# A change to a kernel

A Trainium2 kernel in raw Bass. Each change is traced through the code before it is run; then its result is given, and at the end why.

## The inputs

From the reference program:

~~~python
kernel_name = 'mk_conv_seq_d2_conv_nhwc128_r2_6e53fd'
~~~

The reference program's inputs, by name, type and shape:

~~~text
x: float32 [1, 256, 256, 64]
L0_conv_mask: float32 [1, 256, 256]
L0_conv_ln_w: float32 [64]
L0_conv_ln_b: float32 [64]
L0_conv_W_ap: float32 [64, 64]
L0_conv_b_ap: float32 [64]
L0_conv_W_ag: float32 [64, 64]
L0_conv_b_ag: float32 [64]
L0_conv_W_bp: float32 [64, 64]
L0_conv_b_bp: float32 [64]
L0_conv_W_bg: float32 [64, 64]
L0_conv_b_bg: float32 [64]
L0_conv_W_z: float32 [64, 64]
L0_conv_b_z: float32 [64]
L1_conv_ln1_w: float32 [64]
L1_conv_ln1_b: float32 [64]
L1_conv_left1: float32 [64, 64]
L1_conv_left2: float32 [64, 64]
L1_conv_right1: float32 [64, 64]
L1_conv_right2: float32 [64, 64]
L1_conv_ln2_w: float32 [64]
L1_conv_ln2_b: float32 [64]
L1_conv_out_w: float32 [64, 64]
L1_conv_gate: float32 [64, 64]
~~~

## The kernel

This version passes the check below. Parts that the changes do not touch are left out, as marked.

~~~python
from contextlib import ExitStack
import concourse.bass as bass
from concourse import mybir
F32 = mybir.dt.float32
BF16 = mybir.dt.bfloat16
ALU = mybir.AluOpType
ACT = mybir.ActivationFunctionType
P = 128
C = 64
N = 256
HALVES = N // P
EPS = 1e-5
ROOT_C = C ** 0.5
NEWTON = -0.375 ** 0.5
GUESS = 520673632.0
I32 = mybir.dt.int32
COLS = 8
STEPS = P // COLS
GRP = 16
GROUPS = P // GRP
CHUNKS = HALVES * GROUPS
CG = 8
GROUPS_C = C // CG
RING = 4
CHUNK_RING = 4
STAGED = 4
START = 4
def after(n):
    return START + 1 + n
QUADRANTS = [("z", 0, 0), ("z", 1, 0), ("z", 0, 1), ("z", 1, 1),
             ("x", 0, 0), ("x", 1, 0), ("x", 1, 1), ("x", 0, 1),
             ("p", 1, 1), ("p", 1, 0), ("p", 0, 0), ("p", 0, 1)]
X_BASE, P_BASE, LAST_BASE, M_END = 4 * STEPS, 8 * STEPS, 11 * STEPS, 12 * STEPS
def step(m):
    kind, rh, ch = QUADRANTS[m // STEPS]
    return kind, rh, ch, COLS * (m % STEPS)
def chunk_of(k):
    gens = [(0, "rhs", "col", 0), (0, "lhs", "row", 0), (0, "lhs", "row", 1), (0, "rhs", "col", 1)]
    if k < 4 * CHUNKS:
        layer, op, kind, half = gens[k // CHUNKS]
        i = k % CHUNKS
    elif k < 6 * CHUNKS:
        layer, op, kind, half = 1, ("lhs", "rhs")[k % 2], "row", 1
        i = (k - 4 * CHUNKS) // 2
    else:
        layer, op, kind, half = 1, ("rhs", "lhs")[k // CHUNKS - 6], "row", 0
        i = k % CHUNKS
    return layer, op, kind, half, i % GROUPS, i // GROUPS
DIRECT = 2 * CHUNKS
K_END = 8 * CHUNKS
LOAD_OF = {}
# ... lines 52 to 58 left out
FIRST_OF = {}
LAST_OF = {}
# ... lines 61 to 63 left out
NEEDS = [2 * CHUNKS, 3 * CHUNKS, 4 * CHUNKS, 4 * CHUNKS, 6 * CHUNKS, 7 * CHUNKS, 8 * CHUNKS, 8 * CHUNKS]
RESTORED = {3: "lhs", 7: "rhs"}
UNITS = 2 * GROUPS_C
Z_LAGS = dict(load=-2, stats=0, centre=1, norm=2, high=2, low=3, turn_x=3, xt=4,
              col=4, store=5, project=4, gates=5, make=6)
X_LAGS = dict(turn=0, turn_out=0, mix=1, load=1, add=2, keep=3, stats=3, root=3, centre=4,
              norm=4, high=4, low=5, turn_x=6, xt=6, store=7, project=0, gates=0, make=1)
P_LAGS = dict(stats=0, root=0, centre=0, norm=1, turn=1, turn_out=2, mix=2, spread=-1,
              gate=1, gate_out=3, scale=3, load=3, residual=4, store=5, gate_load=-3, project=0, gates=1, make=1)
LATE_Z_LAGS = dict(Z_LAGS, turn_x=4, xt=5, col=5, store=6)
LAGS = {
# ... lines 75 to 89 left out
    def tick(phase, m=None, halves=(), unit=None, spill=None):
        ticks.append((phase, m, tuple(halves), unit, spill))
    def contraction(q, steps={}, spills={}):
        for u in range(UNITS):
            tick("z in contraction", steps.get(u), unit=(q, u), spill=spills.get(u))
# ... lines 95 to 129 left out
Z_HALF, Z_LATE = 52, 56
OTHERS_AT = 5
ACT_LOADS = 3
OTHERS_GAP = 3
OTHERS_DONE = OTHERS_AT + 4 * OTHERS_GAP
TICKS = schedule()
T_END = len(TICKS)
def due_stages():
    steps, halves, of_half = {}, {}, {}
    for t, (phase, m, hs, _, _) in enumerate(TICKS):
        for stage, lag in LAGS.get(phase, {}).items():
            if stage in ("project", "gates", "make"):
                for h in hs:
                    halves.setdefault((stage, t + lag), []).append(h)
                    of_half[(stage, h)] = t + lag
            elif m is not None:
                steps.setdefault((stage, t + lag), []).append(m)
                of_half[(stage, "step", m)] = t + lag
    return steps, halves, of_half
DUE_STEPS, DUE_HALVES, TICK_OF = due_stages()
# ... lines 150 to 154 left out
def due(stage, t, kinds="zxp"):
    return [m for m in DUE_STEPS.get((stage, t), []) if step(m)[0] in kinds]
def due_halves(stage, t):
    return DUE_HALVES.get((stage, t), [])
def unit_at(t):
    return TICKS[t][3] if 0 <= t < T_END else None
POOL_MASKS = 3 * C // 4
MASK_FIRST = 22
def pool_masks_at(t):
    return range(max(0, t - MASK_FIRST), min(POOL_MASKS, t - MASK_FIRST + 1))
VECTOR_MASKS = {0: ("lhs", 1, 2), 1: ("lhs", 0, 2), 2: ("rhs", 0, 2)}
def together(h):
    return 4 * CHUNKS <= h // 2 < 6 * CHUNKS
def ring_before(n):
    return n - CHUNK_RING
def ring_uses(n):
    return (n - DIRECT) // CHUNK_RING + 1
def by_rows(m):
    return step(m)[0] == "x" or step(m)[1] == 1
def rows_through(m):
    return sum(by_rows(n) for n in range(m + 1))
def source_of(n):
    layer, _, kind, half, _, other = chunk_of(FIRST_OF[n])
    rh, ch = (half, other) if kind == "row" else (other, half)
    return QUADRANTS.index(("z" if layer == 0 else "x", rh, ch))
def load_tick(n):
    stored = TICK_OF[("store", "step", STEPS * (source_of(n) + 1) - 1)]
    if n < DIRECT + CHUNK_RING:
        return max(stored, TICK_OF[("store", "step", Z_LATE - 1)])
    free = TICK_OF[("project", 2 * LAST_OF[ring_before(n)] + 1)]
    return max(stored, free)
LOADS_AT = {}
for _n in sorted(FIRST_OF):
    LOADS_AT.setdefault(load_tick(_n), []).append(_n)
def count_groups():
    groups, before = 0, {}
    for _, _, halves, unit, _ in TICKS:
        for h in halves:
            before[h] = groups
        if unit and unit[1] % 2:
            groups += 1
    return before
GROUPS_BEFORE = count_groups()
def first_after_contraction(h):
    return GROUPS_BEFORE[h] != GROUPS_BEFORE.get(h - 2, 0)
def centre_on_pool(m):
    return m < P_BASE or m >= LAST_BASE
def by_newton(m):
    return m < X_BASE or m >= LAST_BASE
def newton_pair(m):
    return m // 2 if m < X_BASE else (m - LAST_BASE + X_BASE) // 2
def steps_of_pair(pair):
    m = 2 * pair
    return (m, m + 1) if m < X_BASE else (m - X_BASE + LAST_BASE, m - X_BASE + LAST_BASE + 1)
def low_on_pool(m):
    return m < X_BASE and m % 2 == 1 or X_BASE + 3 * STEPS <= m < P_BASE
LOWERED = [sum(low_on_pool(n) == low_on_pool(m) for n in range(m + 1)) for m in range(P_BASE)]
CENTRED = []
for _m in range(M_END):
    CENTRED.append(sum(centre_on_pool(n) == centre_on_pool(_m) for n in range(_m + 1)))
def triangle_layers(nc, x, mask, ln_w, ln_b, W_ap, b_ap, W_ag, b_ag, W_bp, b_bp, W_bg, b_bg,
# ... lines 216 to 218 left out
    xt_dram = [nc.dram_tensor(f"xt{n}", [HALVES, P, GROUPS, N, GRP], BF16).ap() for n in range(2)]
    xcol_dram = nc.dram_tensor("xcol", [HALVES, P, P, P], BF16).ap()
    x1_dram = nc.dram_tensor("x1", [N, N, C], F32).ap()
    spill_dram = [nc.dram_tensor(f"spill{n}", [P, HALVES, C, P], F32).ap() for n in range(2)]
    with ExitStack() as ctx:
        def sb(name, shape, dt=F32):
            return ctx.enter_context(nc.sbuf_tensor(name, shape, dt))
        def sem(name):
            return ctx.enter_context(nc.semaphore(name))
# ... lines 228 to 231 left out
        def quadrant(q):
            if q == 3:
                return lhs_0.rearrange("p (c b n) -> p c b n", c=C, b=2)
            if q == 7:
                return quad_0.rearrange("p (g j c) -> p j g c", g=GROUPS_C, c=CG)
            return (quad_0 if q < 4 else lhs_0).rearrange("p (j c) -> p j c", c=C)
        def operand_of(layer, op, kh):
            if layer == 1 and op == "lhs" and kh == 0:
                return quad_0.rearrange("p (c j) -> p c j", j=P)
            return operand[op][:, kh]
        chunk = sb("chunk", [P, CHUNK_RING, P * GRP], BF16)
        staged = sb("staged", [P, STAGED - 1, P * COLS], BF16)
# ... lines 244 to 249 left out
        gt = split[:, :, :, :, :].bitcast(F32).rearrange("p b t a c -> p b t (a c)")
# ... lines 251 to 259 left out
        ident = sb("ident", [P, P])
# ... lines 261 to 269 left out
        ln2 = sb("ln2", [P, 2])
        c_eps = sb("c_eps", [P, COLS])
        minus_half = sb("minus_half", [P, COLS])
        banks = [ctx.enter_context(nc.psum_tensor(f"bank{n}", [P, 2, 512], F32)) for n in range(2)]
        ps_t = ctx.enter_context(nc.psum_tensor("ps_t", [P, COLS // 2, P], F32))
        ps_w = ctx.enter_context(nc.psum_tensor("ps_w", [P, COLS, C], F32))
# ... lines 276 to 278 left out
        ps_x = ctx.enter_context(nc.psum_tensor("ps_x", [P, 2, COLS, P], BF16))
# ... lines 280 to 305 left out
        contracted, quad_done = sem("contracted"), sem("quad_done")
        turned, turned_out = sem("turned"), sem("turned_out")
        mixed, added = sem("mixed"), sem("added")
        gate_mm, gate_sig, scaled, summed = (sem("gate_mm"), sem("gate_sig"), sem("scaled"),
                                             sem("summed"))
        def low_by(m):
            if m < 0:
                return low_v, START
            return low_p if low_on_pool(m) else low_v, START + LOWERED[m]
        def centred_by(m):
            if m < 0:
                return centred_v, START
            return centred_p if centre_on_pool(m) else centred_v, START + CENTRED[m]
        def newton_of(pair):
            return newton_p if 2 * pair < X_BASE else newton_b
        normed_p = ps_t[:, :, :].rearrange("p n (a c) -> p (n a) c", c=C)
        NORMED_P = OTHERS_DONE + 2
        def normed_of(m):
            if NORMED_P <= m < X_BASE and not low_on_pool(m):
                return normed_p
            return xc[:, m % 2]
        def root_of(m):
            if by_newton(m):
                return newton_of(newton_pair(m))[:, 2 + m // 2 % 2, m % 2]
            return rstd[:, m % 2]
        scratch = quad[:, :, :].rearrange("p j c -> p (j c)")
        at = [0]
        def temp(rows, width):
            at[0] += width
            assert at[0] <= P * C
            return scratch[0:rows, at[0] - width:at[0]]
        resident = {q: memory.bitcast(BF16).rearrange("p (g j r) -> p g j r", g=GROUPS, j=P)
                    for q, memory in ((0, operand["lhs"][:, 1].rearrange("p c j -> p (c j)")), (2, scratch))}
        cols_staged = [opair[:, :, :].rearrange("p n k -> p (n k)").bitcast(BF16)]
        cols_staged += [staged[:, n] for n in range(STAGED - 1)]
        OWN_STAGED = Z_LATE
        def sig_both(s):
            return sig[:, s].rearrange("p c t -> p (c t)").rearrange("p (o c t) -> p o c t", o=2, c=C)
        def col_buffer(m):
            if m < OWN_STAGED:
                return chunk[:, (m // 2) % 2, P * COLS * (m % 2):P * COLS * (m % 2 + 1)]
            return cols_staged[(m - OWN_STAGED) % STAGED]
        sets = [
            (w_lhs[0], W_ag, W_ap, b_ag, b_ap, 0), (w_rhs[0], W_bg, W_bp, b_bg, b_bp, 0),
            (w_lhs[1], right1, right2, None, None, 1), (w_rhs[1], left1, left2, None, None, 1),
            (w_gate, gate, None, None, None, 1),
        ]
        raw = [temp(C, C if s[2] is None else 2 * C) for s in sets]
        scaled_w = [temp(C, C if s[2] is None else 2 * C) for s in sets]
        bias_row = [temp(1, 2 * C) if s[3] is not None else None for s in sets]
        norm_w = [temp(C, 1) for _ in range(2)]
        norm_b = [temp(C, 1) for _ in range(2)]
        fold = temp(C, P)
        put_bias = [temp(C, P) for _ in range(2)]
        bz = temp(P, C)
        bz_rest = [temp(P, C) for _ in range(2)]
        bz_part = [temp(P, C // 2).bitcast(BF16) for _ in range(3)]
        prep_ps = [ps_t[:, 0], banks[0][:, 1, 0:2 * C], ps_t[:, 1], ps_t[:, 2], ps_t[:, 3]]
        PAIRED = X_BASE + 2 * STEPS + 1
        opair_2 = masks[:, 0].rearrange("p h n -> p (h n)").rearrange("p (n k) -> p n k", k=P)
        def opair_of(m):
            return opair_2 if PAIRED <= m < P_BASE and m % 2 else opair[:, :, :]
        def pairs_of_buffers(m):
            return 2 if PAIRED <= m < P_BASE else 1
        def gchunk_of(w):
            return gchunk if w < CHUNKS else chunk[:, w % 2]
        def column(v):
            return v.rearrange("(c a) -> c a", a=1)
        def row(v):
            return v.rearrange("(a c) -> a c", a=1)
        def set_loads(n):
            dst, wg, wv, bg, bv, layer = sets[n]
            todo = [(raw[n][:, 0:C], wg)]
            if wv is not None:
                todo.append((raw[n][:, C:2 * C], wv))
            if bg is not None:
                todo += [(bias_row[n][:, 0:C], row(bg)), (bias_row[n][:, C:2 * C], row(bv))]
            return todo
        def norm_loads(n):
            w, b = ((ln_w, ln_b), (ln1_w, ln1_b))[n]
            return [(norm_w[n], column(w)), (norm_b[n], column(b))]
        FIRST_SET, OTHER_SETS = 1, (0, 2, 3, 4)
        first_loads = set_loads(FIRST_SET) + norm_loads(0)
        loads = [(mask_kj[:, :, :], mask[0].rearrange("(h p) j -> p h j", p=P))]
        loads += set_loads(0) + norm_loads(1)
        act_loads = set_loads(2) + set_loads(3) + set_loads(4)
        for n, v in enumerate((ln2_w, ln2_b)):
            act_loads += [(ln2[h * C:(h + 1) * C, n:n + 1], column(v)) for h in range(2)]
        act_loads.append((bz, row(b_z).broadcast_to([P, C])))
        loads_diag = [(w_out[n][h * C:(h + 1) * C, h * C:(h + 1) * C], w)
# ... lines 396 to 398 left out
        FIRST_LOADED = 16 * len(first_loads)
        LOADED = 16 * (len(loads) + len(act_loads) + len(sp_loads) + len(loads_diag))
        def by_group(columns):
            return columns.rearrange("p (g j r) -> p j g r", g=GROUPS, r=GRP)
        def by_vector(columns):
            return columns.rearrange("p (j g r) -> p j g r", g=GROUPS, r=GRP)
        block = ctx.enter_context(nc.Block())
        @block.sync
        def _(sp):
            for s in x_stored:
                sp.sem_inc(s, 16)
            def load_x(m):
                kind, rh, ch, c0 = step(m)
                sp.wait_ge(*centred_by(m - RING))
                if m - RING >= X_BASE:
                    sp.wait_ge(x_stored[m % RING], 16 * ((m - RING - X_BASE) // RING + 2))
                if m == P_BASE:
                    for n in range(RING):
                        sp.wait_ge(x_stored[n], 16 * (4 * STEPS // RING + 1))
                src = x1_dram if kind == "p" else x3
                sp.dma_start(xin[:, m % RING], src[rh * P:(rh + 1) * P, ch * P + c0:ch * P + c0 + COLS, :]
                             ).then_inc(x_landed[m % RING], 16)
            def load_chunk(n):
# ... lines 422 to 442 left out
            def load_gate(m):
                _, rh, ch, c0 = step(m)
                w = (m - P_BASE) // 2
                if w == 0:
                    for b in range(2):
                        sp.wait_ge(xt_stored[b], 16 * (rows_through(P_BASE - 1) // 4))
                if w == CHUNKS:
                    sp.wait_ge(projected, after(2 * K_END - 1))
                sp.wait_ge(gate_spread, after(w - 1 if w < CHUNKS else w - 2))
                sp.dma_start(gchunk_of(w).rearrange("p (g j r) -> p g j r", g=GROUPS, r=GRP),
                             xt_dram[1][rh, :, :, ch * P + c0:ch * P + c0 + GRP, :]
                             ).then_inc(gchunk_landed[w % 2], 16)
            def store_x(m):
                _, rh, ch, c0 = step(m)
                sp.wait_ge(added, after(m - X_BASE))
                sp.dma_start(x1_dram[rh * P:(rh + 1) * P, ch * P + c0:ch * P + c0 + COLS, :],
                             xin[:, m % RING]).then_inc(x_stored[m % RING], 16)
            def store_xt(m):
                kind, rh, ch, c0 = step(m)
                pair = m // 2
                sp.wait_ge(xt_done, after(m))
                sp.dma_start(xt_dram[kind == "x"][rh, :, :, ch * P + c0 - COLS:ch * P + c0 + COLS, :],
                             xt[:, pair % 2]).then_inc(xt_stored[pair % 2], 16)
            def store_cols(m):
                _, rh, _, c0 = step(m)
                sp.wait_ge(col_done, after(m))
                sp.dma_start(xcol_dram[rh, :, c0:c0 + COLS, :],
                             col_buffer(m).rearrange("p (j r) -> p j r", r=P)
                             ).then_inc(col_stored[m % 4], 16)
            def store_out(m):
                _, rh, ch, c0 = step(m)
                sp.wait_ge(summed, after(m - P_BASE))
                sp.dma_start(out3[rh * P:(rh + 1) * P, ch * P + c0:ch * P + c0 + COLS, :],
                             xin[:, m % RING]).then_inc(x_stored[m % RING], 16)
            def spill(layer, kh, part):
                if layer == 0:
                    if kh == 0:
                        sp.wait_ge(masked_p, 2 * C // 4 + C // 16 * (part + 1))
                    else:
                        sp.wait_ge(masked_v, UNITS // 4 * (part + 1))
                else:
                    sp.wait_ge(made, after(2 * (NEEDS[4] - (0 if kh else CHUNKS)) - 1))
                cs = slice(C // 4 * part, C // 4 * (part + 1))
                sp.dma_start(spill_dram[layer][:, kh, cs, :],
                             operand["lhs" if layer == 0 else "rhs"][:, kh, cs, :]
                             ).then_inc(spilled[layer][kh], 16)
            def restore(layer, group):
                q = 2 if layer == 0 else 6
                if group == 0:
                    for kh in range(HALVES):
                        sp.wait_ge(spilled[layer][kh], 16 * 4)
                sp.wait_ge(contracted, after(GROUPS_C * q + group))
                cs = slice(CG * group, CG * (group + 1))
                sp.dma_start(operand["lhs" if layer == 0 else "rhs"][:, :, cs, :],
                             spill_dram[layer][:, :, cs, :]).then_inc(restored[group], 16)
            for m in range(RING):
                load_x(m)
            for t in range(T_END):
# ... lines 501 to 503 left out
                if t == 1:
                    for dst, src in loads + sp_loads:
                        sp.dma_start(dst, src).then_inc(loaded, 16)
                if t == 3:
                    sp.wait_ge(zeroed, 1)
                    for dst, src in loads_diag:
                        sp.dma_start(dst, src).then_inc(loaded, 16)
                for m in due("keep", t):
                    store_x(m)
# ... lines 513 to 532 left out
        def _(pool):
            g = nc.gpsimd
            for s in (centred_p, low_p, summed, var_done, rooted):
                pool.sem_inc(s, START)
            g.memset(ident[:, :], 0.0).then_inc(idents, 1)
            for w in (*w_out, w_pairs):
                last = g.memset(w[:, :], 0.0)
# ... lines 540 to 547 left out
            def link(ins):
                chain[0] += 1
                ins.then_inc(prep_p, 1)
                pool.wait_ge(prep_p, chain[0])
# ... lines 552 to 562 left out
            def prepare_bias(n):
                if n == 0:
                    pool.wait_ge(loaded, LOADED)
                if n % 2 == 0:
                    link(g.tensor_copy(bz_part[n // 2], bz if n == 0 else bz_rest[n // 2 - 1]))
                else:
                    link(g.tensor_tensor(bz_rest[n // 2], bz if n == 1 else bz_rest[0], bz_part[n // 2],
                                         ALU.subtract))
                if n == 4:
                    for i in range(3):
                        last = g.tensor_copy(bz_rows[32 * i:32 * i + 1, :], bz_part[i][32 * i:32 * i + 1, :])
                    link(last)
            def mask_operand(n):
                kh, c = n // (C // 4) % 2, 4 * (n % (C // 4))
                op, table = ("rhs", mask_kj) if n < 2 * C // 4 else ("lhs", mask_ki)
                if n == 0:
                    pool.wait_ge(masks_turned, 1)
                if c == 0:
                    pool.wait_ge(made, after(CHUNKS * (n // (C // 4) + 1) - 1))
                part = operand[op][:, kh, c:c + 4, :]
                g.tensor_tensor(part, part, table[:, kh, 0:P].unsqueeze(1).broadcast_to([P, 4, P]),
                                ALU.mult).then_inc(masked_p, 1)
            def root(m):
                if m - 2 >= X_BASE:
                    pool.wait_ge(normed, after(m - 2))
                pool.wait_ge(stats_done, after(m))
                g.tensor_tensor(var[:, m % 2], stats[:, m % 4, :, 2], c_eps[:, :], ALU.add).then_inc(var_done, 1)
                pool.wait_ge(var_done, after(m - X_BASE))
                g.tensor_tensor(rstd[:, m % 2], var[:, m % 2], minus_half[:, :], ALU.pow
                                ).then_inc(rooted, 1)
# ... lines 593 to 609 left out
            def low(m):
                h = m % 2
                pool.wait_ge(high_done, after(m))
                g.tensor_tensor(split[:, h, :, 1, 1:], xc[:, h, :, 1:], split[:, h, :, 0, 1:],
                                ALU.subtract).then_inc(low_p, 1)
            def add_residual(m):
                pool.wait_ge(scaled, after(m - P_BASE))
                pool.wait_ge(x_landed[m % RING], 16 * (m // RING + 1))
                g.tensor_tensor(xin[:, m % RING], xin[:, m % RING], gt[:, m % 2], ALU.add
                                ).then_inc(summed, 1)
# ... lines 620 to 636 left out
        def _(act):
# ... lines 638 to 641 left out
            for dst, src in first_loads:
                act.dma_start(dst, src).then_inc(first_loaded, 16)
            act.wait_ge(idents, 3)
            a.activation(sig[0:1, 0, 0, 0:1], ident[0:1, 0:1], ACT.Sigmoid)
            for dst, src in act_loads:
                act.dma_start(dst, src).then_inc(loaded, 16)
            def prepare_first():
                act.wait_ge(prep_p, 1)
                act.wait_ge(first_loaded, FIRST_LOADED)
                a.activation(put_bias[0][:, 0:1], norm_b[0], ACT.Copy)
                a.activation(scaled_w[FIRST_SET], raw[FIRST_SET], ACT.Copy, scale=norm_w[0]).then_inc(prep_a, 1)
            def keep_first():
                act.wait_ge(prep_pe, 1)
                a.activation(sets[FIRST_SET][0][:, 0, :], prep_ps[FIRST_SET], ACT.Copy).then_inc(prep_a, 1)
            def prepare_other(i):
                n = OTHER_SETS[i]
                if i == 0:
                    act.wait_ge(loaded, LOADED)
                    a.activation(put_bias[1][:, 0:1], norm_b[1], ACT.Copy)
                    a.activation(ln2[:, 0:1], ln2[:, 0:1], ACT.Copy, scale=ROOT_C)
                a.activation(scaled_w[n], raw[n], ACT.Copy, scale=norm_w[sets[n][5]]).then_inc(scaled_a, 1)
            def keep_other(i):
                n = OTHER_SETS[i]
                act.wait_ge(prep_pe, 2 + i)
                w = C if sets[n][2] is None else 2 * C
                a.activation(sets[n][0][:, 0, :], prep_ps[n][:, 0:w], ACT.Copy).then_inc(kept_a, 1)
            def keep_masks():
                act.wait_ge(prep_pe, 2 + len(OTHER_SETS))
                a.activation(mask_ki[:, 0, :], ps_t[:, 0:2, :].rearrange("p a b -> p (a b)"), ACT.Copy)
                a.activation(mask_ki[:, 1, :], ps_t[:, 2:4, :].rearrange("p a b -> p (a b)"), ACT.Copy
                             ).then_inc(masks_turned, 1)
            def gates(h):
                s = h % 2
                act.wait_ge(projected, after(h))
                act.wait_ge(made, after(h - 2))
                if together(h):
                    v = banks[s][:, :, :].rearrange("p b (t o c) -> p o c (b t)", o=2, c=2 * C)
                    a.activation(sig_both(s), v[:, :, 0:C, :], ACT.Sigmoid).then_inc(gated, 1)
                    return
                v = banks[s][:, :, :].rearrange("p b (t c) -> p c (b t)", c=2 * C)
                a.activation(sig[:, s], v[:, 0:C, :], ACT.Sigmoid).then_inc(gated, 1)
            def high(m):
                h = m % 2
                act.wait_ge(normed, after(m))
                act.wait_ge(x_turned, after(m - 2))
                a.activation(split[:, h, :, 0, 1:], normed_of(m)[:, :, 1:], ACT.Copy
                             ).then_inc(high_done, 1)
            def turn_out(m):
                o = m - X_BASE
                act.wait_ge(turned, after(o))
                act.wait_ge(mixed, after(o - pairs_of_buffers(m)))
                if o == 0:
                    act.wait_ge(col_stored[OWN_STAGED % 4], 16 * STEPS // 2)
                if m == PAIRED:
                    act.wait_ge(masked_v, 3 * UNITS)
                if m < P_BASE:
                    a.activation(opair_of(m), ps_t[:, :, :], ACT.Copy).then_inc(turned_out, 1)
                else:
                    a.activation(opair_of(m), ps_t[:, :, :], ACT.Identity, scale=ln2[:, 0:1],
                                 bias=ln2[:, 1:2]).then_inc(turned_out, 1)
            def xt_out(m):
                h, pair, q, c0 = m % 2, m // 2, m // STEPS, step(m)[3]
                n = (rows_through(m) - 1) // 2
                act.wait_ge(x_turned, after(m))
                if m == 2 * STEPS:
                    act.wait_ge(ready, 1 + len(OTHER_SETS))
                if q in resident:
                    dst = resident[q][:, :, c0:c0 + COLS, :]
                else:
                    dst = xt[:, pair % 2, :, COLS * h:COLS * (h + 1), :]
                    if n >= 2:
                        act.wait_ge(xt_stored[pair % 2], 16 * (n // 2))
                a.activation(dst.rearrange("p g j r -> p j g r"),
                             ps_x[:, h].rearrange("p j (g r) -> p j g r", r=GRP), ACT.Copy
                             ).then_inc(xt_done, 1)
            def col_out(m):
                act.wait_ge(x_turned, after(m))
                if m >= OWN_STAGED:
                    if m - STAGED >= OWN_STAGED:
                        act.wait_ge(col_stored[m % 4], 16 * ((m - STAGED - 2 * STEPS) // 4 + 1))
                elif m - 4 >= 2 * STEPS:
                    act.wait_ge(col_stored[m % 4], 16 * ((m - 4 - 2 * STEPS) // 4 + 1))
                else:
                    act.wait_ge(projected, after(m - 4))
                a.activation(col_buffer(m).rearrange("p (j r) -> p j r", r=P), ps_x[:, m % 2], ACT.Copy
                             ).then_inc(col_done, 1)
            def gate_out(m):
                n, h = m - P_BASE, m % 2
                act.wait_ge(gate_mm, after(n))
                act.wait_ge(summed, after(n - 2))
                if n < 2:
                    act.wait_ge(x_turned, after(P_BASE - 1))
                a.activation(gt[:, h], ps_g[h], ACT.Sigmoid).then_inc(gate_sig, 1)
            def spread_gate(m):
                w = (m - P_BASE) // 2
                act.wait_ge(gchunk_landed[w % 2], 16 * (w // 2 + 1))
                act.wait_ge(gate_mm, after(2 * w - 3))
                if w == 1:
                    act.wait_ge(mixed, after(4 * STEPS - 1))
                a.activation(by_vector(gspread[w % 2]), by_group(gchunk_of(w)), ACT.Copy).then_inc(gate_spread, 1)
            def fill_quadrant(e):
                q, n = e // GROUPS_C, e % GROUPS_C
                if q == 4 and n == 0:
                    act.wait_ge(turned, after(4 * STEPS - 1))
                if q in (5, 6) and n == 0:
                    act.wait_ge(*centred_by(P_BASE + (q - 4) * STEPS - 1))
                    act.wait_ge(*centred_by(P_BASE + (q - 4) * STEPS - 2))
                act.wait_ge(contracted, after(e))
                src = banks[n % 2][:, :, :].rearrange("p b (c j) -> p (b c) j", j=P)
                if q == 3:
                    dst = quadrant(3)[:, n * CG:(n + 1) * CG]
                    src = src.rearrange("p c (n b) -> p c b n", b=2)
                else:
                    dst = quadrant(7)[:, :, n] if q == 7 else quadrant(q)[:, :, n * CG:(n + 1) * CG]
                    src = src.rearrange("p c j -> p j c")
                a.activation(dst, src, ACT.Copy).then_inc(quad_done, 1)
            for t in range(T_END):
                unit = unit_at(t - 1)
# ... lines 760 to 794 left out
        def _(dve):
# ... lines 796 to 801 left out
            dve.wait_ge(idents, 3)
            v.tensor_copy(ident_b[:, :], ident[:, :]).then_inc(basics, 1)
            def keep_first():
                w = sets[FIRST_SET][0]
                dve.wait_ge(prep_a, 2)
                v.tensor_tensor(w[:, 1, :], prep_ps[FIRST_SET], w[:, 0, :], ALU.subtract).then_inc(ready, 1)
            def keep_other(i):
                n = OTHER_SETS[i]
                w = C if sets[n][2] is None else 2 * C
                dve.wait_ge(kept_a, i + 1)
                if i == len(OTHER_SETS) - 1:
                    dve.wait_ge(prep_p, 9)
                v.tensor_tensor(sets[n][0][:, 1, :], prep_ps[n][:, 0:w], sets[n][0][:, 0, :],
                                ALU.subtract).then_inc(ready, 1)
            def make(h):
# ... lines 817 to 840 left out
                ps = banks[s][:, :, :].rearrange("p b (t c) -> p c (b t)", c=2 * C)
                v.tensor_tensor(dst, ps[:, C:2 * C, :], sig[:, s], ALU.mult).then_inc(made, 1)
            def mask_unit(q, u):
                op, low_kh, high_kh = VECTOR_MASKS[q]
                table, half = (mask_ki, P * (q == 1)) if op == "lhs" else (mask_kj, P)
                dve.wait_ge(made, after(2 * NEEDS[q] - 1))
                dve.wait_ge(masks_turned, 1)
                part = operand[op][:, low_kh:high_kh, CG // 2 * u:CG // 2 * (u + 1), :]
                v.tensor_tensor(part, part, table[:, low_kh:high_kh, half:half + P].unsqueeze(2).broadcast_to(
                    [P, high_kh - low_kh, CG // 2, P]), ALU.mult).then_inc(masked_v, 1)
            def statistics(m):
                kind, _, _, c0 = step(m)
# ... lines 853 to 862 left out
                if kind == "p":
                    dve.wait_ge(quad_done, after(GROUPS_C * (5 + (m - P_BASE) // STEPS) - 1))
                for c in range(0, COLS, 2):
                    if c:
# ... lines 867 to 876 left out
            def root(pair, n):
# ... lines 878 to 880 left out
                if n == 0:
                    dve.wait_ge(rooted_z, after(pair - 1))
                    dve.wait_ge(stats_done, after(steps_of_pair(pair)[1]))
                    if 2 * pair == X_BASE:
                        dve.wait_ge(quad_done, after(8 * GROUPS_C - 1))
                    v.tensor_scalar(minus_var, stats[:, 2 * (pair % 2):2 * (pair % 2) + 2, :, 2],
                                    C * EPS, NEWTON, ALU.add, ALU.mult).then_inc(newton, 1)
                if n == 1:
                    dve.wait_ge(newton, count + 1)
                    v.tensor_scalar(guess[:, :, :].bitcast(I32), minus_var.bitcast(I32), -0.5, GUESS, ALU.mult, ALU.add
                                    ).then_inc(newton, 1)
                if n in (2, 7):
                    dve.wait_ge(newton, count + n)
                    v.tensor_tensor(term, minus_var, guess[:, :, :], ALU.mult).then_inc(newton, 1)
                if n == 3:
                    dve.wait_ge(newton, count + 3)
                    v.tensor_tensor(square[:, :, :], term, guess[:, :, :], ALU.mult).then_inc(newton, 1)
                if n == 4:
                    dve.wait_ge(newton, count + 4)
                    v.tensor_tensor(term, term, guess[:, :, :], ALU.mult).then_inc(newton, 1)
                if n == 5:
                    dve.wait_ge(newton, count + 5)
# ... lines 903 to 908 left out
                if n == 8:
                    dve.wait_ge(newton, count + 8)
                    v.scalar_tensor_tensor(term, term, -0.5 / NEWTON, guess[:, :, :], ALU.mult, ALU.mult
                                           ).then_inc(newton, 1)
                if n == 9:
                    dve.wait_ge(newton, count + 9)
                    dve.wait_ge(normed, after(steps_of_pair(pair)[0] - 3))
                    v.scalar_tensor_tensor(result, term, 1.5, guess[:, :, :], ALU.add, ALU.mult
                                           ).then_inc(rooted_z, 1)
            def root_in_gap():
                if unfinished:
                    pair, n = unfinished.pop()
                    root(pair, n)
                    if n < 9:
                        unfinished.append((pair, n + 1))
            def add(m):
                dve.wait_ge(mixed, after(m - X_BASE))
                dve.wait_ge(x_landed[m % RING], 16 * (m // RING + 1))
                v.tensor_tensor(xin[:, m % RING], xin[:, m % RING], ps_w[:, :, :], ALU.add
                                ).then_inc(added, 1)
            def centre(m):
                kind, _, _, c0 = step(m)
                h = m % 2
                if m - 2 >= P_BASE:
                    dve.wait_ge(turned, after(m - X_BASE - 2))
                else:
                    dve.wait_ge(*low_by(m - 2))
                dve.wait_ge(stats_done, after(m))
                src, lo = (quadrant(4)[:, c0:c0 + COLS], 0) if kind == "p" else (xin[:, m % RING], 1)
                v.tensor_tensor(xc[:, h, :, lo:], src[:, :, lo:],
                                stats[:, m % 4, :, 1:2].broadcast_to([P, COLS, C - lo]),
                                ALU.subtract).then_inc(centred_v, 1)
            def normalise(m):
                h, lo = m % 2, 0 if m >= P_BASE else 1
                if NORMED_P <= m < NORMED_P + 2:
                    dve.wait_ge(masks_turned, 1)
                dve.wait_ge(*centred_by(m))
                dve.wait_ge(*((rooted_z, after(newton_pair(m))) if by_newton(m) else (rooted, after(m - X_BASE))))
                v.tensor_tensor(normed_of(m)[:, :, lo:], xc[:, h, :, lo:],
                                root_of(m).unsqueeze(2).broadcast_to([P, COLS, C - lo]),
                                ALU.mult).then_inc(normed, 1)
            def low(m):
                h = m % 2
                dve.wait_ge(high_done, after(m))
                v.tensor_tensor(split[:, h, :, 1, 1:], normed_of(m)[:, :, 1:], split[:, h, :, 0, 1:],
                                ALU.subtract).then_inc(low_v, 1)
            def scale(m):
                n, h = m - P_BASE, m % 2
                dve.wait_ge(gate_sig, after(n))
                dve.wait_ge(mixed, after(m - X_BASE))
                v.tensor_tensor(gt[:, h], ps_w[:, :, :], gt[:, h], ALU.mult).then_inc(scaled, 1)
            for t in range(T_END):
                halves = due_halves("make", t)
                begun_earlier = [pair for pair, n in unfinished]
                root_in_gap()
                unit = unit_at(t)
                if unit and unit[0] in VECTOR_MASKS and 0 < unit[1] < UNITS - 1:
                    mask_unit(unit[0], unit[1] + 1)
                    root_in_gap()
                for h in halves[:-1]:
                    make(h)
                    root_in_gap()
                for m in due("stats", t):
                    statistics(m)
                    while unfinished:
                        root_in_gap()
                    if by_newton(m) and m % 2:
                        unfinished.append((newton_pair(m), 0))
                        root_in_gap()
                for h in halves[-1:]:
                    make(h)
                    root_in_gap()
                if unit and unit[0] in VECTOR_MASKS and unit[1] == 0:
                    mask_unit(*unit)
                    root_in_gap()
                    mask_unit(unit[0], 1)
                    root_in_gap()
                for m in due("scale", t):
                    scale(m)
                    root_in_gap()
                for m in due("norm", t, "p"):
                    while unfinished and by_newton(m) and unfinished[0][0] == newton_pair(m):
                        root_in_gap()
                    normalise(m)
# ... lines 993 to 997 left out
                for m in due("norm", t, "z"):
                    while unfinished and unfinished[0][0] == m // 2:
                        root_in_gap()
                    normalise(m)
# ... lines 1002 to 1020 left out
        def _(pe):
# ... lines 1022 to 1025 left out
            def prepare(n):
                w = C if sets[n][2] is None else 2 * C
                dst = prep_ps[n][:, 0:w]
                mm(dst, fold, scaled_w[n], start=True, stop=False)
                last = mm(dst, put_bias[sets[n][5]], raw[n], start=False, stop=sets[n][3] is None)
                if sets[n][3] is not None:
                    last = mm(dst, ident[0:1, :], bias_row[n], start=False, stop=True)
                return last
            def prepare_first():
                pe.wait_ge(prep_p, 3)
                pe.wait_ge(prep_a, 1)
                pe.wait_ge(first_loaded, FIRST_LOADED)
                prepare(FIRST_SET).then_inc(prep_pe, 1)
            def prepare_other(i):
                pe.wait_ge(scaled_a, i + 1)
                if i == 0:
                    pe.wait_ge(loaded, LOADED)
                else:
                    pe.wait_ge(ready, 1 + i)
                prepare(OTHER_SETS[i]).then_inc(prep_pe, 1)
            def turn_masks():
                pe.wait_ge(ready, 1 + len(OTHER_SETS))
                for kh in range(HALVES):
                    for ih in range(HALVES):
                        last = nc.tensor.transpose(ps_t[:, 2 * kh + ih, :],
                                                   mask_kj[:, ih, kh * P:(kh + 1) * P], ident[:, :])
                last.then_inc(prep_pe, 1)
            def project(h):
# ... lines 1054 to 1070 left out
                if first_after_contraction(h):
                    pe.wait_ge(quad_done, after(GROUPS_BEFORE[h] - 2 + s))
                if together(h):
                    ps = banks[s][:, :, :].rearrange("p b (t c) -> p (b t) c", c=4 * C)
                    for n in range(COLS // 2):
                        vec = h % 4 * (COLS // 2) + n
                        x_vec = buf.rearrange("p (j r) -> p j r", r=GRP)[:, :, vec]
                        mm(ps[:, n, :], x_vec, w_both[:, 0].rearrange("p o c -> p (o c)"), start=True, stop=False)
                        last = mm(ps[:, n, :], x_vec, w_both[:, 1].rearrange("p o c -> p (o c)"),
                                  start=False, stop=True)
                    last.then_inc(projected, 1)
                    return
                w = (w_lhs if op == "lhs" else w_rhs)[layer]
                ps = banks[s][:, :, :].rearrange("p b (t c) -> p (b t) c", c=2 * C)
                for n in range(COLS):
                    vec = COLS * s + n
# ... lines 1087 to 1090 left out
                    else:
                        x_vec = buf.rearrange("p (j r) -> p j r", r=P)[:, vec, :]
                    mm(ps[:, n, :], x_vec, w[:, 0, :], start=True, stop=False)
                    last = mm(ps[:, n, :], x_vec, w[:, 1, :], start=False, stop=True)
                last.then_inc(projected, 1)
            def contract(q, u):
                e, part = GROUPS_C * q + u // 2, u % 2
                if u == 0:
                    pe.wait_ge(made, after(2 * NEEDS[q] - 1))
                if q == 0:
                    pe.wait_ge(masked_p, 2 * C // 4 + u + 1)
                if q in VECTOR_MASKS:
                    pe.wait_ge(masked_v, UNITS * q + u + 1)
                if part == 0:
                    if q in RESTORED:
                        pe.wait_ge(restored[u // 2], 16 * (1 + q // 4))
                    pe.wait_ge(quad_done, after(e - 2))
                bank = banks[(u // 2) % 2][:, :, :].rearrange("p b (c j) -> p (b c) j", j=P)
                for n in range(CG // 2 * part, CG // 2 * (part + 1)):
                    c = u // 2 * CG + n
                    for kh in range(HALVES):
                        last = mm(bank[:, n], operand_of(q // 4, "lhs", kh)[:, c, :], operand["rhs"][:, kh, c, :],
                                  start=kh == 0, stop=kh == HALVES - 1)
                if part == 1:
                    last.then_inc(contracted, 1)
            def turn(m):
                o, c0 = m - X_BASE, step(m)[3]
                pe.wait_ge(turned_out, after(o - 1))
                if o == 0:
                    pe.wait_ge(*low_by(X_BASE - 2))
                if m < P_BASE:
                    pe.wait_ge(quad_done, after(GROUPS_C * (o // STEPS + 1) - 1))
                    if o < 3 * STEPS:
                        src = quadrant(0)[:, c0:c0 + COLS].rearrange("p (a b) c -> p a (b c)", b=2)
                    else:
                        src = quadrant(3)[:, :, :, c0 // 2:c0 // 2 + COLS // 2].rearrange("p c b n -> p n (c b)")
                else:
                    pe.wait_ge(normed, after(m))
                    src = xc[:, m % 2].rearrange("p (a b) c -> p a (b c)", b=2)
                for n in range(COLS // 2):
                    last = nc.tensor.transpose(ps_t[:, n, :], src[:, n], ident[:, :])
                last.then_inc(turned, 1)
            def mix(m):
                o = m - X_BASE
                pe.wait_ge(turned_out, after(o))
                pe.wait_ge(added, after(min(o - 1, 4 * STEPS - 1)))
                if m < P_BASE:
                    if o == 0:
                        pe.wait_ge(normed, after(X_BASE - 1))
                    layer, w = 0, w_out[0] if o < 3 * STEPS else w_pairs
                    mm(ps_w[:, :, :], ones_b[:, :],
                       bz_rows[:, :].unsqueeze(1).broadcast_to([P, COLS, C]), start=True, stop=True)
                else:
                    layer, w = 1, w_out[1]
                    pe.wait_ge(scaled, after(m - P_BASE - 1))
                for n in range(COLS // 2):
                    last = mm(ps_w[:, 2 * n:2 * n + 2, :], opair_of(m)[:, n, :], w[:, :],
                              start=layer == 1, stop=True,
                              skip_group_check=layer == 0)
                last.then_inc(mixed, 1)
            def turn_x(m):
                h = m % 2
                pe.wait_ge(*low_by(m))
                pe.wait_ge(xt_done, after(m - 2))
                pe.wait_ge(col_done, after(min(m - 2, X_BASE - 1)))
                for n in range(COLS):
                    last = nc.tensor.transpose(ps_x[:, h, n, :],
                                               split[:, h, n].rearrange("p a c -> p (a c)"),
                                               ident_b[:, :])
                last.then_inc(x_turned, 1)
            def gate_product(m):
                n, h = m - P_BASE, m % 2
                if n < 2:
                    pe.wait_ge(xt_done, after(P_BASE - 1))
                pe.wait_ge(gate_spread, after(n // 2))
                pe.wait_ge(gate_sig, after(n - 2))
                for c in range(COLS):
                    x_vec = gspread[(n // 2) % 2].rearrange("p (j r) -> p j r", r=P)[:, COLS * h + c, :]
                    mm(ps_g[h][:, c, :], x_vec, w_gate[:, 0, :], start=True, stop=False)
                    last = mm(ps_g[h][:, c, :], x_vec, w_gate[:, 1, :], start=False, stop=True)
                last.then_inc(gate_mm, 1)
            for t in range(T_END):
                unit = unit_at(t)
                if unit and unit[0] in VECTOR_MASKS:
                    contract(*unit)
                for m in due("turn_x", t):
                    turn_x(m)
                for m in due("gate", t):
                    gate_product(m)
                if unit and unit[0] not in VECTOR_MASKS:
                    contract(*unit)
                for h in due_halves("project", t):
# ... lines 1183 to 1196 left out
_INS = ['x', 'L0_conv_mask', 'L0_conv_ln_w', 'L0_conv_ln_b', 'L0_conv_W_ap', 'L0_conv_b_ap',
# ... lines 1198 to 1201 left out
_OUTS = [((1, 256, 256, 64), 'float32')]
def kernel(**inputs):
# ... lines 1204 to 1209 left out
    for name in _INS:
        a = _np.ascontiguousarray(inputs[name])
        arrays[f"in_{name}_dram"] = a
        args.append(nc.dram_tensor(f"in_{name}_dram", a.shape, _mybir.dt.from_np(a.dtype), kind="ExternalInput").ap())
    for i, (shape, dtype) in enumerate(_OUTS):
        dt = _mybir.dt.from_np(_np.dtype(dtype))
        args.append(nc.dram_tensor(f"out_{i}_dram", shape, dt, kind="ExternalOutput").ap())
# ... lines 1217 to 1221 left out
~~~

## The check

Each version is built for the chip and then run in the instruction-level simulator with its race detector on. The run must end, and the outputs must be finite and agree with the reference within bounds. A version can fail by a data race, a semaphore race, a deadlock, NaN or inf, wrong values, a read of memory that it has not written, or a refusal by the build. The simulator fills memory that was never written with NaN and refuses most reads of bytes that still belong to an earlier tile.

## Change 1, to the kernel above

~~~diff
--- before.py
+++ after.py
@@ -364,9 +364,19 @@
         PAIRED = X_BASE + 2 * STEPS + 1
         opair_2 = masks[:, 0].rearrange("p h n -> p (h n)").rearrange("p (n k) -> p n k", k=P)
         def opair_of(m):
+            if m >= LAST_BASE and m % 2:
+                return opair_3
             return opair_2 if PAIRED <= m < P_BASE and m % 2 else opair[:, :, :]
         def pairs_of_buffers(m):
-            return 2 if PAIRED <= m < P_BASE else 1
+            return 2 if PAIRED <= m < P_BASE or m > LAST_BASE else 1
+        opair_3 = staged[:, 0].bitcast(F32).rearrange("p (n k) -> p n k", k=P)
+        ps_w_pairs = ps_w[:, :, :].rearrange("p (n a) c -> p n (a c)", a=2)
+        def turned_in(m):
+            return ps_w_pairs if m >= LAST_BASE and m % 2 else ps_t[:, :, :]
+        def mixed_in(m):
+            if m < LAST_BASE:
+                return ps_w[:, :, :].rearrange("p (n a) c -> p n a c", a=2)
+            return banks[1][:, :, 0:P * 2].rearrange("p a (n c) -> p n a c", c=C)
         def gchunk_of(w):
             return gchunk if w < CHUNKS else chunk[:, w % 2]
         def column(v):
@@ -697,7 +707,7 @@
                 if m < P_BASE:
                     a.activation(opair_of(m), ps_t[:, :, :], ACT.Copy).then_inc(turned_out, 1)
                 else:
-                    a.activation(opair_of(m), ps_t[:, :, :], ACT.Identity, scale=ln2[:, 0:1],
+                    a.activation(opair_of(m), turned_in(m), ACT.Identity, scale=ln2[:, 0:1],
                                  bias=ln2[:, 1:2]).then_inc(turned_out, 1)
             def xt_out(m):
                 h, pair, q, c0 = m % 2, m // 2, m // STEPS, step(m)[3]
@@ -956,7 +966,8 @@
                 n, h = m - P_BASE, m % 2
                 dve.wait_ge(gate_sig, after(n))
                 dve.wait_ge(mixed, after(m - X_BASE))
-                v.tensor_tensor(gt[:, h], ps_w[:, :, :], gt[:, h], ALU.mult).then_inc(scaled, 1)
+                v.tensor_tensor(gt[:, h].rearrange("p (n a) c -> p n a c", a=2), mixed_in(m),
+                                gt[:, h].rearrange("p (n a) c -> p n a c", a=2), ALU.mult).then_inc(scaled, 1)
             for t in range(T_END):
                 halves = due_halves("make", t)
                 begun_earlier = [pair for pair, n in unfinished]
@@ -1115,7 +1126,9 @@
                     last.then_inc(contracted, 1)
             def turn(m):
                 o, c0 = m - X_BASE, step(m)[3]
-                pe.wait_ge(turned_out, after(o - 1))
+                pe.wait_ge(turned_out, after(o - 2 if m > LAST_BASE else o - 1))
+                if m == LAST_BASE + 1:
+                    pe.wait_ge(scaled, after(m - 2 - P_BASE))
                 if o == 0:
                     pe.wait_ge(*low_by(X_BASE - 2))
                 if m < P_BASE:
@@ -1128,7 +1141,7 @@
                     pe.wait_ge(normed, after(m))
                     src = xc[:, m % 2].rearrange("p (a b) c -> p a (b c)", b=2)
                 for n in range(COLS // 2):
-                    last = nc.tensor.transpose(ps_t[:, n, :], src[:, n], ident[:, :])
+                    last = nc.tensor.transpose(turned_in(m)[:, n, :], src[:, n], ident[:, :])
                 last.then_inc(turned, 1)
             def mix(m):
                 o = m - X_BASE
@@ -1143,7 +1156,14 @@
                 else:
                     layer, w = 1, w_out[1]
                     pe.wait_ge(scaled, after(m - P_BASE - 1))
-                for n in range(COLS // 2):
+                if m == LAST_BASE:
+                    pe.wait_ge(quad_done, after(8 * GROUPS_C - 1))
+                for n in range(COLS // 2 if m >= LAST_BASE else 0):
+                    for b in range(2):
+                        rows = slice(C * b, C * (b + 1))
+                        last = mm(mixed_in(m)[:, n, b], opair_of(m)[rows, n, :], w[rows, rows],
+                                  start=True, stop=True)
+                for n in range(COLS // 2 if m < LAST_BASE else 0):
                     last = mm(ps_w[:, 2 * n:2 * n + 2, :], opair_of(m)[:, n, :], w[:, :],
                               start=layer == 1, stop=True,
                               skip_group_check=layer == 0)
~~~

### Trace

**1. The hunks.**
- H1: `opair_of` gives a new `opair_3` (`staged[:, 0]` as F32) for odd m >= LAST_BASE. `pairs_of_buffers` gives 2 for m > LAST_BASE. `turned_in` gives `ps_w` for those odd m and otherwise `ps_t`. `mixed_in` gives `banks[1][:, :, 0:256]` for m >= LAST_BASE.
- H2: `turn_out` reads `turned_in(m)` on the p path.
- H3: `scale` reads `mixed_in(m)` and views `gt` as (n, a, c).
- H4: `turn` waits for `turned_out` of o-2 when m > LAST_BASE. At LAST_BASE+1 it also waits for `scaled`.
- H5: the transposes write `turned_in(m)`.
- H6: `mix` at LAST_BASE waits for `quad_done`. From LAST_BASE on, each n has two 64-row matmuls into `mixed_in`.

**2. Numbers and shapes.** STEPS = 16, X_BASE = 64, P_BASE = 128, LAST_BASE = 176, M_END = 192. `staged[:, 0]` is 1024 bf16 = 2048 bytes = 512 F32, viewed as 4 x 128, the shape of `ps_t`. `ps_w` is 8 x 64 F32, one bank, and `ps_w_pairs` is 4 x 128. `banks[1]` spans two banks of 512 F32; its slice is 2 x 256, seen as n = 4 (step 64), a = 2 (step 512), c = 64. `opair_3` is assigned after the def that names it, but the function is called only later. No space is added.

**3. Is the split product the same value?** Before, `opair[:, n, :]` (128 rows) met `w_out[1]`, whose printed loads fill only the blocks `[h*C:(h+1)*C, h*C:(h+1)*C]` over a memset of 0. Output pair 2n+b therefore came from rows 64b..64b+63 alone. The new code takes `opair_of(m)[rows, n, :]` with `w[rows, rows]` into `mixed_in(m)[:, n, b]`. `scale` reads index (n, a) against `gt` row 2n+a. The mapping agrees, n = 3 and b = 1 giving column 7.

**4. Are the row tiles legal in PSUM?** Rows 0..63 and 64..127 are different row tiles, and the PSUM page of the Trainium skill warns that different row tiles may not write one bank at the same time. Here b = 0 writes offset 64n of the first bank and b = 1 writes the second, so no bank takes both tiles. Both operands start at partition 0 or both at 64, and each output is [128, 64] F32. Every matmul has `start=True, stop=True`. The same page says a first matmul clears the bank's bits but not its data, so columns written by n = 0 survive n = 1..3, and nothing accumulates.

**5. Who last used `banks[1]`?** Contraction units wrote it and `fill_quadrant` on ScalarE read it. The last is e = 63, n = 7, `banks[1]`. `mix(176)` has `pe.wait_ge(quad_done, after(8 * GROUPS_C - 1))`, which is after(63), so the final read has completed. Layer 1 projections used the banks before contraction 4, whose own wait on `made` covers their readers. Later mixes reuse the region: `mix(177)` waits for `scaled` after(177-128-1) = after(48), the scale of 176. `mix(191)` waits for scale 190. That closes WAR against VectorE.

**6. Can `turn(177)` overwrite `ps_w` too early?** The old reader is `scale(175)`. The added line waits for `scaled` after(177-2-128) = after(47), which is step 175. `mix(176)` no longer writes `ps_w`, so no later product sits there. `turn(179)` waits for `turned_out` after(113), the copy of 177 out of `ps_w`. `turn(191)` waits for that of 189.

For even m, `turn(176)` keeps o-1, the copy of 175 out of `ps_t`. `turn(178)` waits for step 176, the previous `ps_t` reader. Between 176 and 178 nothing else is shown writing `ps_t`.

**7. Do engines meet in a bank?** While ScalarE copies `ps_w` (177), TensorE may turn 178 into `ps_t` or mix 176 into `banks[1]`. VectorE reads `banks[1]` only after `mixed` of that step, and TensorE rewrites it only after `scaled`. `gate_product` writes `ps_g`, whose definition is in left-out lines. Its printed waits on `xt_done` and `x_turned` fit memory shared with `ps_x`. The named tensors `banks`, `ps_t`, `ps_w` and `ps_x` already fill 4+1+1+2 = 8 banks. The alias itself is unseen and is not guessed at further.

**8. The opair buffers.** `turn_out(176)` writes `opair` after `mixed` o-1, the mix of 175, which read `opair`. `turn_out(177)` writes `opair_3` and waits for mix 175. `turn_out(178)` writes `opair` and waits for mix 176, its last reader. `turn_out(179)` waits for mix 177. `turn_out(191)` waits for mix 189. `mix(m)` still waits for `turned_out` after(o), so each pair is complete when read.

**9. Is `staged[:, 0]` free at step 177?** It is `cols_staged[1]`, used by z steps 57 and 61. ScalarE wrote it, and the SP DMA `store_cols(61)` read it last. No printed wait orders ScalarE directly behind `col_stored[1]` for step 61, since `turn_out` at o = 0 waits only on index 0.

The DMA writes `xcol_dram`, which the later rhs column chunks read for layer 0. Their projections feed `made`, then the later contractions, `quad_done` and step 177. The wait that would order that load behind the store is in `load_chunk`, left out. A missing wait there would already be a DRAM race in the passing version. Whether another name aliases `staged` lies in lines 244 to 259, also left out; no printed line shows one.

**10. Operands of `scale` and `turn_out`.** `scale` has one PSUM input and one SBUF input, with three free dims at most. `mask_unit` already issues a three-free-dim `tensor_tensor`, and the scalar-operands page names three 3-D patterns. The output covers exactly the bytes of `gt` it reads, in place and in the same order. `turn_out` reads 4 x 128 contiguous F32 from one bank and writes the same shape; scale and bias stay per partition, unchanged in meaning.

**11. Can the new waits deadlock?** With the printed lags turn = 1, mix = 2 and scale = 3, and one tick a step, `turn(177)` and `mix(176)` fall on one tick. `mix(176)` already waited for `scaled` of 175. `scaled(175)` needs `mix(175)`, one tick earlier on TensorE, and `gate_sig(175)`, whose product (lag 1) is two ticks earlier. `gate_out(175)` waits for `summed` of 173, which needs `scale(173)`, also earlier.

With the printed lags and one tick a step, the work on VectorE before `scale(175)` would include normalise 176, which needs centre 176. The GpSimd centre body is left out; the VectorE form waits for `turned` two steps back. None of these needs `turn(177)`. `quad_done` 63 is already required by the statistics of step 176. No cycle appears, though the exact tick list is in left-out `schedule` lines.

**12. Counters and buffers upstream.** `turned`, `turned_out`, `mixed` and `scaled` still rise once per step from one engine each, so no wait is met by a different increment. Relaxing `turn` to o-2 does not touch `xc`: `turn(m)` still waits for `normed` of m, and its increments stay in order.

**13. Weighing.** The riskiest new access is the write of `ps_w` by `turn(177)`, closed by `pe.wait_ge(scaled, after(m - 2 - P_BASE))`. Next is `banks[1]`, closed by the `quad_done` wait. What remains open is a hidden alias of `staged`. The forecast is a pass.

Verdict before the run: it passes the check (chance of passing: 83 in 100).

### Result

The version passed the check.

## Why change 1 passed

A near version failed with a data race:

~~~text
PsumBankConflict: PSUM bank conflict (core 0): PE WRITE(bank1) and the earlier DVE READ(bank1) both use PSUM bank 2, partitions 0-31, and nothing orders them: the earlier instruction is DVE instruction #1861 and engine PE is only synchronized with DVE instructions through #1847.
Prior Instruction I-9382 : DVE TensorTensor wait:S[mixed]>=117 out=[dt.float32@split_set:[[1024, 128], [1, 512]]] in=[dt.float32@bank1_set:[[1024, 128], [64, 4], [512, 2], [1, 64]], dt.float32@split_set:[[1024, 128], [1, 512]]] op=AluOpType.mult  update:S[scaled]++1
[cut]
~~~

From that version to this one:

~~~diff
--- before.py
+++ after.py
@@ -377,5 +377,5 @@
             if m < LAST_BASE:
                 return ps_w[:, :, :].rearrange("p (n a) c -> p n a c", a=2)
-            return banks[1][:, :, 256 * (m % 2):256 * (m % 2 + 1)].rearrange("p a (n c) -> p n a c", c=C)
+            return banks[1][:, :, 0:P * 2].rearrange("p a (n c) -> p n a c", c=C)
         def gchunk_of(w):
             return gchunk if w < CHUNKS else chunk[:, w % 2]
@@ -1156,5 +1156,5 @@
                 else:
                     layer, w = 1, w_out[1]
-                    pe.wait_ge(scaled, after(m - P_BASE - (2 if m > LAST_BASE else 1)))
+                    pe.wait_ge(scaled, after(m - P_BASE - 1))
                 if m == LAST_BASE:
                     pe.wait_ge(quad_done, after(8 * GROUPS_C - 1))
~~~

The rule, from the PSUM page of the Trainium skill and matching the message, is that two engines must not touch one bank × quadrant at the same time, even at disjoint columns.

From `LAST_BASE` on, every product of `mix` goes into `banks[1][:, :, 0:P * 2]`, one region for all steps, while VectorE's `scale` reads it. `mix(177)` must therefore follow `scale(176)`. `pe.wait_ge(scaled, after(m - P_BASE - 1))` is `after(48)` = 53 there, exactly the count that `scale(176)` brings. The increment is on the reading instruction.

The near version alternated halves, `256 * (m % 2)`, and relaxed the wait to m - 2. `mix(177)` then waited for `after(47)` = 52, the scale of 175. The named read waits for `mixed` >= 117 = `after(112)`, which is step 176, from columns 0 to 255. The PE write is not printed by step; it is likely `mix(177)` at columns 256 to 511. These are different bytes of the same bank, unordered.

The other risks close as well: `quad_done` 63 before `mix(176)`, `scaled` `after(47)` before `turn(177)` writes `ps_w`, and the two row tiles in separate banks.

On a chip. No chip run of this version is shown, and a pass in the simulator leaves that open.

The trace in hindsight. Steps 5 and 7 decided it: `mix(177)` waits for `after(48)`, so TensorE rewrites `banks[1]` only after `scaled`.

Step 5 has one false sentence: "Layer 1 projections used the banks before contraction 4, whose own wait on `made` covers their readers." `NEEDS[4]` is 6 * CHUNKS = 96 of 128 chunks; the rest are covered by contraction 5 (7 * CHUNKS) and contraction 6 (8 * CHUNKS). The close stands, because `quad_done` 63 follows all of them.

Step 7 misplaces a wait: `gate_product` prints a wait on `xt_done` but none on `x_turned`. That one is in `gate_out`, which writes `gt`, a view of the `split` that `turn_x` reads, so it says nothing about `ps_g`. The verdict does not rest on it.

Steps 7, 9 and 11 rested partly on left-out lines: the `ps_g` definition, `load_chunk` and possible aliases of `staged`, and the tick list. The pass settles for the simulator the doubt about `staged` and the deadlock doubt.

To carry over. When a PSUM product is moved or double-buffered, check the producer's wait by bank × quadrant: halves of one bank are not two buffers when TensorE writes one while VectorE reads the other.
